# A change to a kernel

A Trainium2 kernel in raw Bass. Each change is traced through the code before it is run; then its result is given, and at the end why.

## The inputs

From the reference program:

~~~python
kernel_name = 'mk_macaron_d1_jaxref_r8_6b4119'
~~~

The reference program's inputs, by name, type and shape:

~~~text
L0_attn_x: float32 [4, 512, 128]
L0_attn_Wq: float32 [64, 64]
L0_attn_Wk: float32 [64, 64]
L0_attn_Wv: float32 [64, 64]
L0_attn_Wo: float32 [128, 64]
L0_attn_bo: float32 [128]
L0_ffn_Wq: float32 [128, 128]
L0_ffn_Wk_c: float32 [128, 32]
L0_ffn_Wv_c: float32 [128, 32]
L0_ffn_Wk: float32 [32, 128]
L0_ffn_Wv: float32 [32, 128]
L0_ffn_Wo: float32 [128, 128]
L0_ffn_W_shared_in: float32 [128, 512]
L0_ffn_W_shared_out: float32 [256, 128]
L0_ffn_W1_shared: float32 [128, 512]
L0_ffn_W2_experts: float32 [8, 256, 128]
L0_ffn_Wg_gate: float32 [128, 2]
L0_ffn_We_gate: float32 [128, 8]
L0_ffn_group_bias: float32 [2]
L0_ffn_expert_bias: float32 [8]
L0_ffn_norm1_w: float32 [128]
L0_ffn_norm2_w: float32 [128]
~~~

## The kernel

This version passes the check below. Parts that the changes do not touch are left out, as marked.

~~~python
from contextlib import ExitStack
import concourse.bass as bass
from concourse import mybir
import numpy as np
F32 = mybir.dt.float32
BF16 = mybir.dt.bfloat16
ALU = mybir.AluOpType
ACT = mybir.ActivationFunctionType
AX = mybir.AxisListType
B, S, C = 4, 512, 128
TT = S // 128
H = 16
HH = H // 2
G4 = H // 4
LAYERS = 3
UNITS = LAYERS * B
E_GRP, EPG = 2, 4
E = E_GRP * EPG
HID = 256
DC = 32
LN_EPS, RMS_EPS = 1e-5, 1e-6
PARTS = 3
COL = 32
VW = 9
ONE_COL = 8
AUG_RING = 3
MAX_RING, EXP_RING = 3, 2
TILES = H * TT
VECTOR_SPLITS = {0}
VECTOR_EXPERTS = {UNITS - 1}
P_RING = 2
def is_ffn(u):
    return u // B != 1
def ffn_index(u):
    return u if u < B else (B if u < 2 * B else u - B)
def before(u):
    return u - 1 if is_ffn(u - 1) else u - 1 - B
def head_dim(u):
    return C // H if is_ffn(u) else C // 2 // H
def product_rows(u):
    return head_dim(u) * PARTS * PARTS
def stack_dmas(u):
    return 2 * PARTS + 1 + (product_rows(u) < product_rows(0))
class Banks:
    def __init__(self):
        self.uses = [0] * (2 + MAX_RING + EXP_RING)
        self.order = list(range(len(self.uses)))
    def take(self, count, free):
        taken = []
        for _ in range(count):
            bank = next(i for i in self.order if i < free)
            self.order.remove(bank)
            self.order.append(bank)
            self.uses[bank] += 1
            taken.append((bank, self.uses[bank] - 1))
        return taken
PREP = {"norm_stats": [5], "norm_apply": [7], "x_transpose": [10], "qk_project": [14, 26], "qk_split": [19, 27],
        "v_project": [16], "stack": [26, 44]}
PREP_SECOND = {"norm_stats": [0], "norm_apply": [10], "x_transpose": [13], "qk_project": [13, 30],
               "qk_split": [26, 43], "v_project": [27], "stack": [28, 62]}
PREP_ATTN = {"norm_stats": [5], "norm_apply": [7], "x_transpose": [11], "qk_project": [14, 26], "qk_split": [22, 40],
             "v_project": [15], "stack": [26, 56]}
POST = {"heads_out": [1, 3, 4, 5], "heads_transpose": [7], "out_project": [9], "rms_stats": [13, 61],
# ... lines 64 to 66 left out
POST_ATTN = {"heads_out": [2, 2, 3, 3], "heads_transpose": [8], "out_project": [10], "attn_out": [12]}
POST_LAST_BUT_ONE = {"heads_out": [3, 3, 5, 5], "heads_transpose": [8], "out_project": [9], "rms_stats": [11, 61],
# ... lines 69 to 71 left out
POST_LAST = {"heads_out": [3, 3, 4, 4], "heads_transpose": [7], "out_project": [8], "rms_stats": [10],
             "rms_apply1": [10], "x1_transpose": [13], "logits": [15], "mlp_up": [14, 18, 23, 27],
             "router": [17, 18, 18, 24, 26, 26, 28, 30], "shared_out": [28],
             "expert": [36, 36, 37, 42, 43, 43, 48, 52]}
MAX_LATE = 15
ROWS_LATE = [5, 5]
WEIGH_LATE = 2
def prep_steps(u):
    at = PREP_SECOND if u == 1 else PREP if is_ffn(u) else PREP_ATTN
    steps = [(at[name][0], (name, u)) for name in ("norm_stats", "norm_apply", "x_transpose")]
    steps += [(at["qk_project"][0], ("qk_project", u, 0)), (at["qk_split"][0], ("qk_split", u, 0)),
              (at["v_project"][0], ("v_project", u)),
              (at["qk_project"][1], ("qk_project", u, 1)), (at["qk_split"][1], ("qk_split", u, 1))]
    return steps + [(at["stack"][qk], ("stack", u, qk)) for qk in range(2)]
def post_steps(u):
    at = POST_LAST if u == UNITS - 1 else POST_LAST_BUT_ONE if u == UNITS - 2 else POST if is_ffn(u) else POST_ATTN
    def several(name):
        return [(place, (name, u, i)) for i, place in enumerate(at[name])]
# ... lines 90 to 100 left out
ONE_BANK = {"x_transpose", "qk_project", "v_project", "heads_transpose", "out_project", "x1_transpose", "logits", "shared_out",
            "expert", "max_rows", "heads_out"}
TWO_BANKS = {"mlp_up"}
def plan():
    order = []
    first_place = -2 * TILES
    places = [[] for _ in range((UNITS + 5) * TILES)]
    def put(place, *step):
        places[place - first_place].append(step)
    for i in range(UNITS * TILES):
        put(i, "exp_scores", i // TILES, i % TILES // 4, i % 4)
    for u in range(UNITS):
        start = (u - 1) * TILES + MAX_LATE
        for m in range(TILES):
            put(start + m, "max_scores", u, m // TT, m % TT)
        for half in range(2):
            end = start + TILES // 2 * (half + 1) - 1
            put(end, "max_parts", u, half)
            put(end + ROWS_LATE[half], "max_rows", u, half)
        for s in range(TILES // 4):
            late = u * TILES + 4 * s + 3 + WEIGH_LATE
            put(late, "weigh_v", u, s)
            if s % TT == TT - 1:
                put(late, "heads_evacuate", u, s // TT)
    for t in range(-2, UNITS + 1):
        side = []
        if 0 <= t - 1:
            side += post_steps(t - 1)
        if t + 2 < UNITS:
            side += prep_steps(t + 2)
        for place, step in side:
            put(t * TILES + place, *step)
    banks = Banks()
    out = []
    max_end = (UNITS - 1) * TILES + MAX_LATE
    exp_end = UNITS * TILES
    for place, steps in enumerate(places, first_place):
        free = 2 + MAX_RING * (place >= max_end) + EXP_RING * (place >= exp_end)
        for step in steps:
            name, u = step[0], step[1]
            use = banks.take(2 if name in TWO_BANKS else 1 if name in ONE_BANK else 0, free)
            out.append((name, u, step[2:], use))
    return out
def macaron(nc, x, w, out):
    steps = plan()
    with ExitStack() as ctx:
        def sb(name, shape, dt=F32):
            return ctx.enter_context(nc.sbuf_tensor(name, shape, dt))
        def sem(name):
            return ctx.enter_context(nc.semaphore(name))
        X = sb("X", [128, B, TT, C])
# ... lines 152 to 158 left out
        q_aug = sb("q_aug", [128, AUG_RING, H, S], BF16)
        k_aug = sb("k_aug", [128, AUG_RING, H, S], BF16)
        v_aug = sb("v_aug", [128, AUG_RING, TT, H * VW])
        maxes = sb("maxes", [128, 2, 2, TT, HH])
        max_rest = sb("max_rest", [128, TT, HH])
        max_parts = sb("max_parts", [128, TT, PARTS, HH], BF16)
        maxT = sb("maxT", [PARTS * HH, S], BF16)
        probs = sb("probs", [128, P_RING, 4, S])
        heads = sb("heads", [128, G4, S])
        denom = sb("denom", [128, TT, H])
# ... lines 169 to 218 left out
        identb = sb("identb", [128, 128], BF16)
        power = sb("power", [128, TT])
        ones_row = sb("ones_row", [PARTS, 1, S], BF16)
        order0 = sb("order0", [128, TT, EPG])
        ps_max = ctx.enter_context(nc.psum_tensor("ps_max", [128, MAX_RING, S], F32))
        ps_exp = ctx.enter_context(nc.psum_tensor("ps_exp", [128, EXP_RING, S], F32))
        ps_out = ctx.enter_context(nc.psum_tensor("ps_out", [128, S], F32))
        ps = ctx.enter_context(nc.psum_tensor("ps", [128, 2, S], F32))
        scratch = nc.dram_tensor("qk_parts", [2, 2, PARTS, C // H, H, S], BF16, kind="Internal").ap()
        scratch_max = nc.dram_tensor("max_parts_rows", [2, PARTS, HH, S], BF16, kind="Internal").ap()
        early_loaded = sem("early_loaded")
        late_loaded = sem("late_loaded")
        x_loaded = sem("x_loaded")
        fused_done = sem("fused_done")
        fused_copied = sem("fused_copied")
        ones_set = sem("ones_set")
        aug_cleared = sem("aug_cleared")
        tables_loaded = sem("tables_loaded")
        identb_set = sem("identb_set")
        x0_loaded = sem("x0_loaded")
# ... lines 239 to 242 left out
        bank_full = [sem(f"bank_full{i}") for i in range(len(spare))]
        bank_free = [sem(f"bank_free{i}") for i in range(len(spare))]
        stats_done = sem("stats_done")
        rstd_done = sem("rstd_done")
# ... lines 247 to 249 left out
        aug_loaded = [sem(f"aug_loaded{i}") for i in range(AUG_RING)]
        max_full = sem("max_full")
        max_done = sem("max_done")
        max_split = sem("max_split")
        maxT_stored = sem("maxT_stored")
        max_loaded = [sem("max_loaded0"), sem("max_loaded1")]
        exp_full = sem("exp_full")
        exp_done = sem("exp_done")
        out_done = sem("out_done")
# ... lines 259 to 291 left out
        EARLY, LATE = 16 * len(early), 16 * len(late)
        scale = float(np.float32(1) / np.sqrt(np.float32(C // H)))
        uses = {(name, u, *args): use for name, u, args, use in steps}
        def pe_done(engine, *step):
            i, n = uses[step][-1]
            engine.wait_ge(bank_full[i], n + 1)
        def stacked(engine, u):
            engine.wait_ge(aug_loaded[u % AUG_RING], 16 * sum(stack_dmas(v) for v in range(u % AUG_RING, u + 1, AUG_RING)))
        def taken(engine, *step):
            for i, n in uses[step]:
                engine.wait_ge(bank_free[i], n + 1)
        block = ctx.enter_context(nc.Block())
        def experts_added(engine, u):
            if u in VECTOR_EXPERTS:
                for t in range(TT):
                    taken(engine, "expert", u, t, 1)
            else:
                engine.wait_ge(expert_added, TT * (ffn_index(u) + 1))
        def split(eng, seq, own_wait, u, qk):
            rows = H * head_dim(u)
            q = qf[0:rows, :]
            taken(eng, "qk_project", u, qk)
            if is_ffn(u):
                seq(eng.tensor_tensor(rope_s[:, :], rope_s[:, :], sinT[:, :], ALU.mult))
                own_wait()
                if u + qk:
                    eng.wait_ge(part_done, PARTS * (2 * u + qk))
                seq(eng.tensor_tensor(q, rope_c[:, :], rope_s[:, :], ALU.add))
                own_wait()
            if u:
                eng.wait_ge(parts_stored[qk], PARTS * 16 * u)
            h, m, l = (parts[0:rows, qk, c, :] for c in range(PARTS))
            n = PARTS * (2 * u + qk)
            eng.tensor_copy(h, q).then_inc(part_done, 1)
            eng.wait_ge(part_done, n + 1)
            seq(eng.tensor_tensor(rest[0:rows, :], q, h, ALU.subtract))
            own_wait()
            eng.tensor_copy(m, rest[0:rows, :]).then_inc(part_done, 1)
            eng.wait_ge(part_done, n + 2)
            eng.tensor_tensor(l, rest[0:rows, :], m, ALU.subtract).then_inc(part_done, 1)
        @block.sync
        def _(sp):
            sp.dma_start(X[:, 0, :, :], x[0].rearrange("(t p) c -> p t c", p=128)).then_inc(x0_loaded, 16)
            for to, of in early[1::2]:
                sp.dma_start(to, of).then_inc(early_loaded, 16)
            for to, of in ((cosT, w["cosT"]), (sinT, w["sinT"])):
                sp.dma_start(to[:, :], of).then_inc(tables_loaded, 16)
            for b in range(1, B):
                sp.dma_start(X[:, b, :, :], x[b].rearrange("(t p) c -> p t c", p=128)).then_inc(x_loaded, 16)
            for to, of in late:
                sp.dma_start(to, of).then_inc(late_loaded, 16)
            for name, u, args, use in steps:
                d, r, f = head_dim(u), u % AUG_RING, ffn_index(u)
                rows = H * d
                if name == "qk_split":
                    qk, = args
                    if u >= 2 and qk == 0:
                        stacked(sp, u - 2)
                    for c in range(PARTS):
                        sp.wait_ge(part_done, PARTS * (2 * u + qk) + c + 1)
                        sp.dma_start(scratch[u % 2, qk, c, 0:d, :, :].rearrange("d h n -> h d n"),
                                     parts[0:rows, qk, c, :]).then_inc(parts_stored[qk], 16)
                elif name == "stack":
                    qk, = args
                    sp.wait_ge(parts_stored[qk], PARTS * 16 * (u + 1))
                    if u < 2:
                        sp.wait_ge(aug_cleared, u + 1)
                    if u >= AUG_RING:
                        sp.wait_ge(exp_full, TILES * (u - AUG_RING + 1))
                    aug = (q_aug, k_aug)[qk]
                    v = scratch[u % 2, qk, :, 0:d, :, :]
                    for s in range(PARTS):
                        of = v if qk else v[s:s + 1].to_broadcast([PARTS, d, H, S])
                        sp.dma_start(aug[PARTS * d * s:PARTS * d * (s + 1), r, :, :], of).then_inc(aug_loaded[r], 16)
                    if qk:
                        p0 = product_rows(u)
                        sp.dma_start(k_aug[p0:p0 + PARTS, r, :, :], ones_row[:, :, :].to_broadcast([PARTS, H, S]))\
                            .then_inc(aug_loaded[r], 16)
                        if p0 < product_rows(0):
                            n = product_rows(0) - p0
                            sp.dma_start(k_aug[p0 + PARTS:p0 + PARTS + n, r, :, :],
                                         k_aug[128 - n:128, r, :, :]).then_inc(aug_loaded[r], 16)
                elif name == "max_rows":
                    half, = args
                    taken(sp, "max_rows", u, half)
                    if u:
                        sp.wait_ge(max_loaded[half], 16 * u)
                    sp.dma_start(scratch_max[half].rearrange("c h n -> (c h) n"), maxT[:, :]).then_inc(maxT_stored, 16)
                    sp.wait_ge(maxT_stored, 16 * (2 * u + half + 1))
                    p0 = product_rows(u)
                    sp.dma_start(q_aug[p0:p0 + PARTS, r, half * HH:(half + 1) * HH, :],
                                 scratch_max[half]).then_inc(max_loaded[half], 16)
                elif name == "unit_out" and u // B == LAYERS - 1:
                    b = u % B
                    sp.wait_ge(x_done, u + 1)
                    sp.dma_start(out[b].rearrange("(t p) c -> p t c", p=128), X[:, b, :, :]).then_inc(stored, 16)
                elif name == "finish":
                    t, = args
                    sp.wait_ge(finished, t + 1)
                    sp.dma_start(out[u % B, t * 128:(t + 1) * 128, :], X[:, u % B, t, :]).then_inc(stored, 16)
            sp.wait_ge(stored, 16 * (B - 1 + TT))
        @block.tensor
        def _(pe):
            def bank(use):
                i, n = use
                if n:
                    pe.wait_ge(bank_free[i], n)
                elif 2 <= i < 2 + MAX_RING:
                    pe.wait_ge(max_done, UNITS * TILES)
                elif i >= 2:
                    pe.wait_ge(exp_done, UNITS * TILES)
                return spare[i]
            pe.wait_ge(early_loaded, EARLY)
            for i in range(2):
                pe.matmul(ps_out[:, i * C:(i + 1) * C], kcT[:, i, :], kv2[:, i, :], start=True, stop=True).then_inc(fused_done, 1)
            for name, u, args, use in steps:
                d, r, b, f, ffn = head_dim(u), u % AUG_RING, u % B, ffn_index(u), is_ffn(u)
                rows = H * d
                if name == "x_transpose":
                    pe.wait_ge(src_done, u + 1)
                    o = bank(use[0])
                    for t in range(TT):
                        mm = pe.transpose(o[0:rows, t * 128:(t + 1) * 128], src[:, b, t, 0:rows], ident[:, :])
                    mm.then_inc(bank_full[use[0][0]], 1)
                elif name == "qk_project":
                    qk, = args
# ... lines 418 to 420 left out
                    pe.matmul(bank(use[0])[0:rows, :], (wq, wk)[qk][:, :] if ffn else awq[:, qk, :], xT[0:rows, :],
                              start=True, stop=True).then_inc(bank_full[use[0][0]], 1)
                elif name == "v_project":
                    taken(pe, "x_transpose", u)
                    o = bank(use[0])
                    wv_ = wv[:, :] if ffn else awq[:, 2, :]
                    for t in range(TT):
                        mm = pe.matmul(o[:, t * rows:(t + 1) * rows], xT[0:rows, t * 128:(t + 1) * 128], wv_,
                                       start=True, stop=True)
                    mm.then_inc(bank_full[use[0][0]], 1)
                elif name == "max_scores":
                    h, qt = args
                    n, k = u * TILES + h * TT + qt, product_rows(u)
                    if h == 0 and qt == 0:
                        stacked(pe, u)
                    if n >= MAX_RING:
                        pe.wait_ge(max_done, n - MAX_RING + 1)
                    pe.matmul(ps_max[:, n % MAX_RING, :], q_aug[0:k, r, h, qt * 128:(qt + 1) * 128],
                              k_aug[0:k, r, h, :], start=True, stop=True).then_inc(max_full, 1)
                elif name == "max_rows":
                    half, = args
                    pe.wait_ge(max_split, 2 * u + half + 1)
                    if u + half == 0:
                        pe.wait_ge(identb_set, 1)
                    o = bank(use[0]).bitcast(BF16)
                    for t in range(TT):
                        mm = pe.transpose(o[0:PARTS * HH, t * 128:(t + 1) * 128],
                                          max_parts[:, t, :, :].rearrange("p c h -> p (c h)"), identb[:, :])
                    mm.then_inc(bank_full[use[0][0]], 1)
                elif name == "exp_scores":
                    s, c = args
                    kt, h = s % TT, 4 * (s // TT) + c
                    n = u * TILES + 4 * s + c
                    if h % HH == 0 and kt == 0:
                        pe.wait_ge(max_loaded[h // HH], 16 * (u + 1))
                    if n >= EXP_RING:
                        pe.wait_ge(exp_done, n - EXP_RING + 1)
                    pe.matmul(ps_exp[:, n % EXP_RING, :], k_aug[:, r, h, kt * 128:(kt + 1) * 128],
                              q_aug[:, r, h, :], start=True, stop=True).then_inc(exp_full, 1)
                elif name == "weigh_v":
                    s, = args
                    g, kt, n = s // TT, s % TT, u * 16 + s
# ... lines 463 to 467 left out
                    for c in range(4):
                        h = 4 * g + c
                        mm = pe.matmul(ps_out[COL * c:COL * c + VW, :], v_aug[:, r, kt, h * VW:(h + 1) * VW],
                                       probs[:, n % P_RING, c, :], start=(kt == 0), stop=(kt == TT - 1))
                    mm.then_inc(out_done, 1)
                elif name == "heads_out":
                    t, = args
# ... lines 475 to 479 left out
                    for g in range(G4):
                        mm = pe.transpose(o[:, g * 128:(g + 1) * 128], heads[:, g, t * 128:(t + 1) * 128], ident[:, :])
                    mm.then_inc(bank_full[use[0][0]], 1)
                elif name == "heads_transpose":
                    taken(pe, "heads_out", u, TT - 1)
                    o = bank(use[0])
                    for t in range(TT):
                        mm = pe.transpose(o[0:rows, t * 128:(t + 1) * 128], attn[:, t, 0:rows], ident[:, :])
                    mm.then_inc(bank_full[use[0][0]], 1)
                elif name == "out_project":
                    taken(pe, "heads_transpose", u)
                    o = bank(use[0])
                    for t in range(TT):
                        mm = pe.matmul(o[:, t * C:(t + 1) * C], attnT[0:rows, t * 128:(t + 1) * 128],
                                       wo[:, :] if ffn else awo[:, :], start=True, stop=True)
                    mm.then_inc(bank_full[use[0][0]], 1)
                elif name == "x1_transpose":
                    pe.wait_ge(x1_done, f + 1)
                    o = bank(use[0])
                    for t in range(TT):
                        mm = pe.transpose(o[:, t * 128:(t + 1) * 128], src[:, b, t, :], ident[:, :])
                    mm.then_inc(bank_full[use[0][0]], 1)
                elif name == "logits":
                    taken(pe, "x1_transpose", u)
# ... lines 504 to 533 left out
        def _(dve):
            own = [0]
            def seq(ins):
                own[0] += 1
                ins.then_inc(dve_seq, 1)
            def own_wait():
                dve.wait_ge(dve_seq, own[0])
            def full(use):
                i, n = use
                dve.wait_ge(bank_full[i], n + 1)
                return spare[i]
            dve.wait_ge(x0_loaded, 16)
            for name, u, args, use in steps:
# ... lines 547 to 563 left out
                elif name == "norm_apply":
                    dve.wait_ge(rstd_done, u + 1)
                    own_wait()
                    dve.wait_ge(stats_done, u + 1)
# ... lines 568 to 577 left out
                elif name == "qk_project" and ffn:
                    qk, = args
                    if u + qk:
                        dve.wait_ge(part_done, PARTS * (2 * u + qk))
                    o = full(use[0])
                    if u + qk == 0:
# ... lines 584 to 588 left out
                elif name == "max_scores":
                    h, qt = args
                    n = u * TILES + h * TT + qt
                    if h == 0 and qt == 0 and u >= 2:
                        dve.wait_ge(max_split, 2 * (u - 1))
                    dve.wait_ge(max_full, n + 1)
                    dve.tensor_reduce(maxes[:, u % 2, h // HH, qt, h % HH:h % HH + 1], ps_max[:, n % MAX_RING, :],
                                      AX.X, ALU.max).then_inc(max_done, 1)
                elif name == "heads_out":
                    t, = args
# ... lines 599 to 631 left out
                elif name == "router":
# ... lines 633 to 636 left out
                    elif k == 4:
                        dve.wait_ge(router_act, f + 1)
                        dve.tensor_reduce(e_sum[:, :, :], ez[:, :, 0:EPG], AX.X, ALU.add).then_inc(router_dve, 1)
                    elif k == 6:
                        dve.wait_ge(router_pool, 4 * f + 3)
# ... lines 642 to 657 left out
                elif name == "expert":
# ... lines 659 to 673 left out
                    else:
# ... lines 675 to 677 left out
                        dve.tensor_tensor(prod[:, n % 2, half, :, :], o,
                                          gate[:, t, half * EPG:(half + 1) * EPG].unsqueeze(2)
                                          .to_broadcast([128, EPG, C]), ALU.mult).then_inc(bank_free[use[0][0]], 1)
                elif name == "rms_apply2":
                    dve.wait_ge(rms_done, 2 * f + 2)
# ... lines 683 to 688 left out
                elif name == "finish":
# ... lines 690 to 693 left out
                    own_wait()
                    dve.tensor_tensor(X[:, b, t, :], X[:, b, t, :], src[:, b, t, :], ALU.add).then_inc(finished, 1)
        @block.scalar
        def _(act):
            def full(use):
                i, n = use
                act.wait_ge(bank_full[i], n + 1)
                return spare[i]
            for to, of in early[0::2]:
                act.dma_start(to, of).then_inc(early_loaded, 16)
            act.wait_ge(early_loaded, EARLY)
            act.activation(identb[:, :], ident[:, :], ACT.Copy).then_inc(identb_set, 1)
            act.wait_ge(ones_set, 1)
            for name, u, args, use in steps:
# ... lines 708 to 714 left out
                elif name == "qk_project" and not ffn:
                    qk, = args
                    act.wait_ge(part_done, PARTS * (2 * u + qk))
                    ins = act.activation(qf[0:rows, :], full(use[0])[0:rows, :], ACT.Copy)
                    ins.then_inc(bank_free[use[0][0]], 1)
                elif name == "v_project":
                    if u >= AUG_RING:
                        act.wait_ge(out_done, 16 * (u - AUG_RING + 1))
                    to = v_aug[:, r, :, :].rearrange("p t (h e) -> p (t h) e", e=VW)[:, :, 0:d]
                    ins = act.activation(to, full(use[0])[:, 0:TT * rows].rearrange("p (m e) -> p m e", e=d), ACT.Copy)
                    ins.then_inc(bank_free[use[0][0]], 1)
                elif name == "max_rows":
                    half, = args
                    if u + half:
                        act.wait_ge(maxT_stored, 16 * (2 * u + half))
                    n = PARTS * HH
                    ins = act.activation(maxT[:, :], full(use[0]).bitcast(BF16)[0:n, 0:S], ACT.Copy)
                    ins.then_inc(bank_free[use[0][0]], 1)
                elif name == "exp_scores":
                    s, c = args
                    n, step = u * TILES + 4 * s + c, u * 16 + s
                    act.wait_ge(exp_full, n + 1)
                    if c == 0 and step >= P_RING:
                        act.wait_ge(out_done, step - P_RING + 1)
                    act.activation(probs[:, step % P_RING, c, :], ps_exp[:, n % EXP_RING, :], ACT.Exp,
                                   scale=scale).then_inc(exp_done, 1)
                elif name == "heads_evacuate":
                    g, = args
                    act.wait_ge(out_done, u * 16 + TT * (g + 1))
                    if u:
                        pe_done(act, "heads_out", u - 1, TT - 1)
                    act.activation(heads[:, g, :], ps_out[:, :], ACT.Copy).then_inc(heads_done, 1)
                elif name == "heads_transpose":
                    if u:
# ... lines 749 to 778 left out
                elif name == "mlp_up":
                    c, = args
                    if f:
                        pe_done(act, *(("shared_out", before(u)) if c < 2 else ("expert", before(u), TT - 1, 1)))
                    act.activation(hidden[:, c, :], full(use[0]), ACT.Tanh, scale=0.5).then_inc(tanh_done, 1)
        @block.gpsimd
        def _(pool):
            own = [0]
            def seq(ins):
                own[0] += 1
                ins.then_inc(pool_seq, 1)
                return ins
            def own_wait():
                pool.wait_ge(pool_seq, own[0])
# ... lines 793 to 802 left out
            for name, u, args, use in steps:
                d, r, b, f, ffn = head_dim(u), u % AUG_RING, u % B, ffn_index(u), is_ffn(u)
                rows = H * d
                if name == "norm_stats":
# ... lines 807 to 809 left out
                    if u:
                        pool.wait_ge(src_done, u)
                    pool.tensor_tensor(rstd[:, :], var_eps[:, :], power[:, :], ALU.pow).then_inc(rstd_done, 1)
                    if u < 2:
                        pool.wait_ge(rstd_done, u + 1)
                        if u == 0:
                            seq(pool.memset(k_aug[64:128, 0:1, :, :].bitcast(F32), 0.0))
                            own_wait()
                            pool.memset(q_aug[64:128, 0:1, :, :].bitcast(F32), 0.0).then_inc(aug_cleared, 1)
                            pool.wait_ge(aug_cleared, 1)
                            seq(pool.memset(k_aug[64:128, 1:, :, :].bitcast(F32), 0.0))
                            own_wait()
                        else:
                            pool.memset(q_aug[64:128, 1:, :, :].bitcast(F32), 0.0).then_inc(aug_cleared, 1)
                            pool.wait_ge(aug_cleared, 2)
                elif name == "qk_split" and u not in VECTOR_SPLITS:
                    split(pool, seq, own_wait, u, *args)
                elif name == "max_parts":
                    half, = args
                    pool.wait_ge(max_done, u * TILES + TILES // 2 * (half + 1))
                    if u + half:
                        pe_done(pool, "max_rows", *((u, 0) if half else (u - 1, 1)))
                    mx = maxes[:, u % 2, half, :, :]
                    h, m, l = (max_parts[:, :, c, :] for c in range(PARTS))
                    seq(pool.tensor_scalar(h, mx, -1.0, None, ALU.mult))
                    own_wait()
                    seq(pool.tensor_tensor(max_rest[:, :, :], mx, h, ALU.add))
                    own_wait()
                    seq(pool.tensor_scalar(m, max_rest[:, :, :], -1.0, None, ALU.mult))
                    own_wait()
                    seq(pool.tensor_tensor(max_rest[:, :, :], max_rest[:, :, :], m, ALU.add))
                    own_wait()
                    pool.tensor_scalar(l, max_rest[:, :, :], -1.0, None, ALU.mult).then_inc(max_split, 1)
                elif name == "rms_stats":
                    which, = args
                    pool.wait_ge(sums_done, 2 * f + which + 1)
# ... lines 846 to 850 left out
                elif name == "router":
                    k, = args
                    wide = [128, TT, EPG]
                    if k == 0:
# ... lines 855 to 867 left out
                        own_wait()
                        pool.tensor_tensor(e_in[:, :, :], e_in[:, :, :], e_tmp[:, :, :], ALU.add).then_inc(router_pool, 1)
                    elif k == 2:
                        pool.wait_ge(router_dve, 3 * f + 1)
# ... lines 872 to 942 left out
_PLAIN = ["ffn_Wq", "ffn_Wo", "ffn_Wk", "ffn_Wv", "ffn_W_shared_in", "ffn_W1_shared", "ffn_W_shared_out",
          "ffn_W2_experts", "ffn_Wg_gate", "ffn_We_gate", "ffn_group_bias", "ffn_expert_bias", "ffn_norm1_w",
          "ffn_norm2_w", "attn_bo"]
_TURNED = ["ffn_Wk_c", "ffn_Wv_c", "attn_Wq", "attn_Wk", "attn_Wv", "attn_Wo"]
def shape_constants():
    dh = C // H
    inv = (1.0 / np.power(np.float32(10000.0), np.arange(0, dh, 2, dtype=np.float32) / np.float32(dh))).astype(np.float32)
    ang = np.arange(S, dtype=np.float32)[:, None] * inv[None, :]
    rows = (np.arange(C) % dh) // 2
    sign = np.where(np.arange(C) % 2 == 0, np.float32(-1), np.float32(1))[:, None]
    out = {"cosT": np.cos(ang).T[rows], "sinT": sign * np.sin(ang).T[rows], "ident": np.eye(128)}
    out = {k: np.ascontiguousarray(v, dtype=np.float32) for k, v in out.items()}
    return out
def kernel(**inputs):
# ... lines 957 to 966 left out
    for name, a in arrays.items():
        feed[f"in_{name}_dram"] = a
        aps[name] = nc.dram_tensor(f"in_{name}_dram", a.shape, mybir.dt.from_np(a.dtype), kind="ExternalInput").ap()
    out = nc.dram_tensor("out_0_dram", (B, S, C), F32, kind="ExternalOutput").ap()
# ... lines 971 to 974 left out
~~~

## The check

Each version is built for the chip and then run in the instruction-level simulator with its race detector on. The run must end, and the outputs must be finite and agree with the reference within bounds. A version can fail by a data race, a semaphore race, a deadlock, NaN or inf, wrong values, a read of memory that it has not written, or a refusal by the build. The simulator fills memory that was never written with NaN and refuses most reads of bytes that still belong to an earlier tile.

## Change 1, to the kernel above

~~~diff
--- before.py
+++ after.py
@@ -29,6 +29,9 @@
 VECTOR_SPLITS = {0}
 VECTOR_EXPERTS = {UNITS - 1}
 P_RING = 2
+PIECES = 4
+STACK_DMAS = 1 + PARTS + 1
+EARLY_UNITS = {0, 1}
 def is_ffn(u):
     return u // B != 1
 def ffn_index(u):
@@ -39,8 +42,19 @@
     return C // H if is_ffn(u) else C // 2 // H
 def product_rows(u):
     return head_dim(u) * PARTS * PARTS
-def stack_dmas(u):
-    return 2 * PARTS + 1 + (product_rows(u) < product_rows(0))
+def stack_pieces(u):
+    return PIECES if u == 0 else 1
+def max_pieces(u):
+    return PIECES if u in EARLY_UNITS else 2
+def piece_heads(u, i):
+    n = H // max_pieces(u)
+    return i * n, n
+def piece_of(u, h):
+    return h // (H // max_pieces(u))
+def max_rows_before(u):
+    return sum(max_pieces(v) for v in range(u))
+def slot_uses(u, i):
+    return sum(i < max_pieces(v) for v in range(u))
 class Banks:
     def __init__(self):
         self.uses = [0] * (2 + MAX_RING + EXP_RING)
@@ -56,8 +70,10 @@
         return taken
 PREP = {"norm_stats": [5], "norm_apply": [7], "x_transpose": [10], "qk_project": [14, 26], "qk_split": [19, 27],
         "v_project": [16], "stack": [26, 44]}
-PREP_SECOND = {"norm_stats": [0], "norm_apply": [10], "x_transpose": [13], "qk_project": [13, 30],
-               "qk_split": [26, 43], "v_project": [27], "stack": [28, 62]}
+PREP_SECOND = {"norm_stats": [52], "norm_apply": [56], "x_transpose": [58], "qk_project": [61, 70],
+               "qk_split": [65, 74], "v_project": [66], "stack": [76, 86]}
+PREP_THIRD = {"norm_stats": [22], "norm_apply": [26], "x_transpose": [28], "qk_project": [31, 42],
+              "qk_split": [35, 46], "v_project": [36], "stack": [52, 62]}
 PREP_ATTN = {"norm_stats": [5], "norm_apply": [7], "x_transpose": [11], "qk_project": [14, 26], "qk_split": [22, 40],
              "v_project": [15], "stack": [26, 56]}
 POST = {"heads_out": [1, 3, 4, 5], "heads_transpose": [7], "out_project": [9], "rms_stats": [13, 61],
@@ -73,11 +89,11 @@
              "rms_apply1": [10], "x1_transpose": [13], "logits": [15], "mlp_up": [14, 18, 23, 27],
              "router": [17, 18, 18, 24, 26, 26, 28, 30], "shared_out": [28],
              "expert": [36, 36, 37, 42, 43, 43, 48, 52]}
-MAX_LATE = 15
-ROWS_LATE = [5, 5]
+MAX_LATE = [36, 36] + [20] * (UNITS - 2)
+ROWS_LATE = 5
 WEIGH_LATE = 2
 def prep_steps(u):
-    at = PREP_SECOND if u == 1 else PREP if is_ffn(u) else PREP_ATTN
+    at = PREP_SECOND if u == 1 else PREP_THIRD if u == 2 else PREP if is_ffn(u) else PREP_ATTN
     steps = [(at[name][0], (name, u)) for name in ("norm_stats", "norm_apply", "x_transpose")]
     steps += [(at["qk_project"][0], ("qk_project", u, 0)), (at["qk_split"][0], ("qk_split", u, 0)),
               (at["v_project"][0], ("v_project", u)),
@@ -110,13 +126,13 @@
     for i in range(UNITS * TILES):
         put(i, "exp_scores", i // TILES, i % TILES // 4, i % 4)
     for u in range(UNITS):
-        start = (u - 1) * TILES + MAX_LATE
+        start = (u - 1) * TILES + MAX_LATE[u]
         for m in range(TILES):
             put(start + m, "max_scores", u, m // TT, m % TT)
-        for half in range(2):
-            end = start + TILES // 2 * (half + 1) - 1
-            put(end, "max_parts", u, half)
-            put(end + ROWS_LATE[half], "max_rows", u, half)
+        for i in range(max_pieces(u)):
+            end = start + TILES // max_pieces(u) * (i + 1) - 1
+            put(end, "max_parts", u, i)
+            put(end + ROWS_LATE, "max_rows", u, i)
         for s in range(TILES // 4):
             late = u * TILES + 4 * s + 3 + WEIGH_LATE
             put(late, "weigh_v", u, s)
@@ -132,7 +148,7 @@
             put(t * TILES + place, *step)
     banks = Banks()
     out = []
-    max_end = (UNITS - 1) * TILES + MAX_LATE
+    max_end = (UNITS - 1) * TILES + MAX_LATE[UNITS - 1]
     exp_end = UNITS * TILES
     for place, steps in enumerate(places, first_place):
         free = 2 + MAX_RING * (place >= max_end) + EXP_RING * (place >= exp_end)
@@ -159,10 +175,10 @@
         q_aug = sb("q_aug", [128, AUG_RING, H, S], BF16)
         k_aug = sb("k_aug", [128, AUG_RING, H, S], BF16)
         v_aug = sb("v_aug", [128, AUG_RING, TT, H * VW])
-        maxes = sb("maxes", [128, 2, 2, TT, HH])
+        maxes = sb("maxes", [128, 2, TT, H])
         max_rest = sb("max_rest", [128, TT, HH])
-        max_parts = sb("max_parts", [128, TT, PARTS, HH], BF16)
-        maxT = sb("maxT", [PARTS * HH, S], BF16)
+        max_parts = sb("max_parts", [128, TT * PARTS * HH], BF16)
+        maxT = sb("maxT", [TT * PARTS * HH, 128], BF16)
         probs = sb("probs", [128, P_RING, 4, S])
         heads = sb("heads", [128, G4, S])
         denom = sb("denom", [128, TT, H])
@@ -224,15 +240,14 @@
         ps_exp = ctx.enter_context(nc.psum_tensor("ps_exp", [128, EXP_RING, S], F32))
         ps_out = ctx.enter_context(nc.psum_tensor("ps_out", [128, S], F32))
         ps = ctx.enter_context(nc.psum_tensor("ps", [128, 2, S], F32))
-        scratch = nc.dram_tensor("qk_parts", [2, 2, PARTS, C // H, H, S], BF16, kind="Internal").ap()
-        scratch_max = nc.dram_tensor("max_parts_rows", [2, PARTS, HH, S], BF16, kind="Internal").ap()
+        scratch = nc.dram_tensor("qk_parts", [2, 2, PARTS * C * S], BF16, kind="Internal").ap()
+        scratch_max = nc.dram_tensor("max_parts_rows", [PIECES, PARTS * HH * S], BF16, kind="Internal").ap()
         early_loaded = sem("early_loaded")
         late_loaded = sem("late_loaded")
         x_loaded = sem("x_loaded")
         fused_done = sem("fused_done")
         fused_copied = sem("fused_copied")
         ones_set = sem("ones_set")
-        aug_cleared = sem("aug_cleared")
         tables_loaded = sem("tables_loaded")
         identb_set = sem("identb_set")
         x0_loaded = sem("x0_loaded")
@@ -252,7 +267,8 @@
         max_done = sem("max_done")
         max_split = sem("max_split")
         maxT_stored = sem("maxT_stored")
-        max_loaded = [sem("max_loaded0"), sem("max_loaded1")]
+        first_loaded = [sem(f"first_loaded{i}") for i in range(PIECES)]
+        max_loaded = [sem(f"max_loaded{i}") for i in range(PIECES)]
         exp_full = sem("exp_full")
         exp_done = sem("exp_done")
         out_done = sem("out_done")
@@ -296,7 +312,18 @@
             i, n = uses[step][-1]
             engine.wait_ge(bank_full[i], n + 1)
         def stacked(engine, u):
-            engine.wait_ge(aug_loaded[u % AUG_RING], 16 * sum(stack_dmas(v) for v in range(u % AUG_RING, u + 1, AUG_RING)))
+            if u == 0:
+                for i in range(PIECES):
+                    engine.wait_ge(first_loaded[i], 16 * STACK_DMAS)
+            else:
+                n = sum(1 for v in range(u % AUG_RING, u + 1, AUG_RING) if v)
+                engine.wait_ge(aug_loaded[u % AUG_RING], 16 * STACK_DMAS * n)
+        def scratch_rows(u, qk):
+            d = head_dim(u)
+            v = scratch[u % 2, qk, 0:PARTS * H * d * S]
+            if qk:
+                return v.rearrange("(d c h n) -> d c h n", d=d, c=PARTS, h=H)
+            return v.rearrange("(c d h n) -> c d h n", d=d, c=PARTS, h=H)
         def taken(engine, *step):
             for i, n in uses[step]:
                 engine.wait_ge(bank_free[i], n + 1)
@@ -349,38 +376,43 @@
                         stacked(sp, u - 2)
                     for c in range(PARTS):
                         sp.wait_ge(part_done, PARTS * (2 * u + qk) + c + 1)
-                        sp.dma_start(scratch[u % 2, qk, c, 0:d, :, :].rearrange("d h n -> h d n"),
+                        to = scratch_rows(u, qk)[:, c, :, :] if qk else scratch_rows(u, qk)[c, :, :, :]
+                        sp.dma_start(to.rearrange("d h n -> h d n"),
                                      parts[0:rows, qk, c, :]).then_inc(parts_stored[qk], 16)
                 elif name == "stack":
                     qk, = args
                     sp.wait_ge(parts_stored[qk], PARTS * 16 * (u + 1))
-                    if u < 2:
-                        sp.wait_ge(aug_cleared, u + 1)
                     if u >= AUG_RING:
                         sp.wait_ge(exp_full, TILES * (u - AUG_RING + 1))
-                    aug = (q_aug, k_aug)[qk]
-                    v = scratch[u % 2, qk, :, 0:d, :, :]
-                    for s in range(PARTS):
-                        of = v if qk else v[s:s + 1].to_broadcast([PARTS, d, H, S])
-                        sp.dma_start(aug[PARTS * d * s:PARTS * d * (s + 1), r, :, :], of).then_inc(aug_loaded[r], 16)
-                    if qk:
-                        p0 = product_rows(u)
-                        sp.dma_start(k_aug[p0:p0 + PARTS, r, :, :], ones_row[:, :, :].to_broadcast([PARTS, H, S]))\
-                            .then_inc(aug_loaded[r], 16)
-                        if p0 < product_rows(0):
-                            n = product_rows(0) - p0
-                            sp.dma_start(k_aug[p0 + PARTS:p0 + PARTS + n, r, :, :],
-                                         k_aug[128 - n:128, r, :, :]).then_inc(aug_loaded[r], 16)
+                    p0, pieces = product_rows(u), stack_pieces(u)
+                    n = H // pieces
+                    for i in range(pieces):
+                        landed = aug_loaded[r] if u else first_loaded[i]
+                        heads_i = slice(i * n, (i + 1) * n)
+                        of = scratch_rows(u, qk)[:, :, heads_i, :]
+                        if qk == 0:
+                            of = of.rearrange("c d h n -> (c d) h n").unsqueeze(1)
+                            sp.dma_start(q_aug[0:p0, r, heads_i, :], of.to_broadcast([PARTS * d, PARTS, n, S]))\
+                              .then_inc(landed, 16)
+                        else:
+                            for s in range(PARTS):
+                                sp.dma_start(k_aug[PARTS * d * s:PARTS * d * (s + 1), r, heads_i, :],
+                                             of.rearrange("d c h n -> (d c) h n")).then_inc(landed, 16)
+                            sp.dma_start(k_aug[p0:p0 + PARTS, r, heads_i, :],
+                                         ones_row[:, :, :].to_broadcast([PARTS, n, S])).then_inc(landed, 16)
                 elif name == "max_rows":
-                    half, = args
-                    taken(sp, "max_rows", u, half)
-                    if u:
-                        sp.wait_ge(max_loaded[half], 16 * u)
-                    sp.dma_start(scratch_max[half].rearrange("c h n -> (c h) n"), maxT[:, :]).then_inc(maxT_stored, 16)
-                    sp.wait_ge(maxT_stored, 16 * (2 * u + half + 1))
+                    i, = args
+                    taken(sp, "max_rows", u, i)
+                    h0, n = piece_heads(u, i)
+                    rows_i = scratch_max[i, 0:PARTS * n * S]
+                    if slot_uses(u, i):
+                        sp.wait_ge(max_loaded[i], 16 * slot_uses(u, i))
+                    sp.dma_start(rows_i.rearrange("(c t q) -> t c q", t=TT, q=128), maxT[0:TT * PARTS * n, :])\
+                        .then_inc(maxT_stored, 16)
+                    sp.wait_ge(maxT_stored, 16 * (max_rows_before(u) + i + 1))
                     p0 = product_rows(u)
-                    sp.dma_start(q_aug[p0:p0 + PARTS, r, half * HH:(half + 1) * HH, :],
-                                 scratch_max[half]).then_inc(max_loaded[half], 16)
+                    sp.dma_start(q_aug[p0:p0 + PARTS, r, h0:h0 + n, :],
+                                 rows_i.rearrange("(c h n) -> c h n", h=n, n=S)).then_inc(max_loaded[i], 16)
                 elif name == "unit_out" and u // B == LAYERS - 1:
                     b = u % B
                     sp.wait_ge(x_done, u + 1)
@@ -431,32 +463,34 @@
                 elif name == "max_scores":
                     h, qt = args
                     n, k = u * TILES + h * TT + qt, product_rows(u)
-                    if h == 0 and qt == 0:
+                    if u == 0 and qt == 0 and h % (H // PIECES) == 0:
+                        pe.wait_ge(first_loaded[h // (H // PIECES)], 16 * STACK_DMAS)
+                    elif h == 0 and qt == 0:
                         stacked(pe, u)
                     if n >= MAX_RING:
                         pe.wait_ge(max_done, n - MAX_RING + 1)
                     pe.matmul(ps_max[:, n % MAX_RING, :], q_aug[0:k, r, h, qt * 128:(qt + 1) * 128],
                               k_aug[0:k, r, h, :], start=True, stop=True).then_inc(max_full, 1)
                 elif name == "max_rows":
-                    half, = args
-                    pe.wait_ge(max_split, 2 * u + half + 1)
-                    if u + half == 0:
+                    i, = args
+                    pe.wait_ge(max_split, max_rows_before(u) + i + 1)
+                    if u + i == 0:
                         pe.wait_ge(identb_set, 1)
-                    o = bank(use[0]).bitcast(BF16)
-                    for t in range(TT):
-                        mm = pe.transpose(o[0:PARTS * HH, t * 128:(t + 1) * 128],
-                                          max_parts[:, t, :, :].rearrange("p c h -> p (c h)"), identb[:, :])
-                    mm.then_inc(bank_full[use[0][0]], 1)
+                    n = TT * PARTS * piece_heads(u, i)[1]
+                    pe.transpose(bank(use[0]).bitcast(BF16)[0:n, 0:128], max_parts[:, 0:n], identb[:, :])\
+                      .then_inc(bank_full[use[0][0]], 1)
                 elif name == "exp_scores":
                     s, c = args
                     kt, h = s % TT, 4 * (s // TT) + c
                     n = u * TILES + 4 * s + c
-                    if h % HH == 0 and kt == 0:
-                        pe.wait_ge(max_loaded[h // HH], 16 * (u + 1))
+                    if h % (H // max_pieces(u)) == 0 and kt == 0:
+                        i = piece_of(u, h)
+                        pe.wait_ge(max_loaded[i], 16 * (slot_uses(u, i) + 1))
                     if n >= EXP_RING:
                         pe.wait_ge(exp_done, n - EXP_RING + 1)
-                    pe.matmul(ps_exp[:, n % EXP_RING, :], k_aug[:, r, h, kt * 128:(kt + 1) * 128],
-                              q_aug[:, r, h, :], start=True, stop=True).then_inc(exp_full, 1)
+                    k = product_rows(u) + PARTS
+                    pe.matmul(ps_exp[:, n % EXP_RING, :], k_aug[0:k, r, h, kt * 128:(kt + 1) * 128],
+                              q_aug[0:k, r, h, :], start=True, stop=True).then_inc(exp_full, 1)
                 elif name == "weigh_v":
                     s, = args
                     g, kt, n = s // TT, s % TT, u * 16 + s
@@ -590,9 +624,9 @@
                     h, qt = args
                     n = u * TILES + h * TT + qt
                     if h == 0 and qt == 0 and u >= 2:
-                        dve.wait_ge(max_split, 2 * (u - 1))
+                        dve.wait_ge(max_split, max_rows_before(u - 1))
                     dve.wait_ge(max_full, n + 1)
-                    dve.tensor_reduce(maxes[:, u % 2, h // HH, qt, h % HH:h % HH + 1], ps_max[:, n % MAX_RING, :],
+                    dve.tensor_reduce(maxes[:, u % 2, qt, h:h + 1], ps_max[:, n % MAX_RING, :],
                                       AX.X, ALU.max).then_inc(max_done, 1)
                 elif name == "heads_out":
                     t, = args
@@ -724,11 +758,11 @@
                     ins = act.activation(to, full(use[0])[:, 0:TT * rows].rearrange("p (m e) -> p m e", e=d), ACT.Copy)
                     ins.then_inc(bank_free[use[0][0]], 1)
                 elif name == "max_rows":
-                    half, = args
-                    if u + half:
-                        act.wait_ge(maxT_stored, 16 * (2 * u + half))
-                    n = PARTS * HH
-                    ins = act.activation(maxT[:, :], full(use[0]).bitcast(BF16)[0:n, 0:S], ACT.Copy)
+                    i, = args
+                    if u + i:
+                        act.wait_ge(maxT_stored, 16 * (max_rows_before(u) + i))
+                    n = TT * PARTS * piece_heads(u, i)[1]
+                    ins = act.activation(maxT[0:n, :], full(use[0]).bitcast(BF16)[0:n, 0:128], ACT.Copy)
                     ins.then_inc(bank_free[use[0][0]], 1)
                 elif name == "exp_scores":
                     s, c = args
@@ -810,36 +844,26 @@
                     if u:
                         pool.wait_ge(src_done, u)
                     pool.tensor_tensor(rstd[:, :], var_eps[:, :], power[:, :], ALU.pow).then_inc(rstd_done, 1)
-                    if u < 2:
-                        pool.wait_ge(rstd_done, u + 1)
-                        if u == 0:
-                            seq(pool.memset(k_aug[64:128, 0:1, :, :].bitcast(F32), 0.0))
-                            own_wait()
-                            pool.memset(q_aug[64:128, 0:1, :, :].bitcast(F32), 0.0).then_inc(aug_cleared, 1)
-                            pool.wait_ge(aug_cleared, 1)
-                            seq(pool.memset(k_aug[64:128, 1:, :, :].bitcast(F32), 0.0))
-                            own_wait()
-                        else:
-                            pool.memset(q_aug[64:128, 1:, :, :].bitcast(F32), 0.0).then_inc(aug_cleared, 1)
-                            pool.wait_ge(aug_cleared, 2)
                 elif name == "qk_split" and u not in VECTOR_SPLITS:
                     split(pool, seq, own_wait, u, *args)
                 elif name == "max_parts":
-                    half, = args
-                    pool.wait_ge(max_done, u * TILES + TILES // 2 * (half + 1))
-                    if u + half:
-                        pe_done(pool, "max_rows", *((u, 0) if half else (u - 1, 1)))
-                    mx = maxes[:, u % 2, half, :, :]
-                    h, m, l = (max_parts[:, :, c, :] for c in range(PARTS))
+                    i, = args
+                    pool.wait_ge(max_done, u * TILES + TILES // max_pieces(u) * (i + 1))
+                    if u + i:
+                        pe_done(pool, "max_rows", *((u, i - 1) if i else (u - 1, max_pieces(u - 1) - 1)))
+                    h0, n = piece_heads(u, i)
+                    mx, left = maxes[:, u % 2, :, h0:h0 + n], max_rest[:, :, 0:n]
+                    split_rows = max_parts[:, 0:TT * PARTS * n].rearrange("p (t c h) -> p t c h", t=TT, c=PARTS)
+                    h, m, l = (split_rows[:, :, c, :] for c in range(PARTS))
                     seq(pool.tensor_scalar(h, mx, -1.0, None, ALU.mult))
                     own_wait()
-                    seq(pool.tensor_tensor(max_rest[:, :, :], mx, h, ALU.add))
-                    own_wait()
-                    seq(pool.tensor_scalar(m, max_rest[:, :, :], -1.0, None, ALU.mult))
-                    own_wait()
-                    seq(pool.tensor_tensor(max_rest[:, :, :], max_rest[:, :, :], m, ALU.add))
-                    own_wait()
-                    pool.tensor_scalar(l, max_rest[:, :, :], -1.0, None, ALU.mult).then_inc(max_split, 1)
+                    seq(pool.tensor_tensor(left, mx, h, ALU.add))
+                    own_wait()
+                    seq(pool.tensor_scalar(m, left, -1.0, None, ALU.mult))
+                    own_wait()
+                    seq(pool.tensor_tensor(left, left, m, ALU.add))
+                    own_wait()
+                    pool.tensor_scalar(l, left, -1.0, None, ALU.mult).then_inc(max_split, 1)
                 elif name == "rms_stats":
                     which, = args
                     pool.wait_ge(sums_done, 2 * f + which + 1)
~~~

### Trace

1. Hunks in the diff's order.
- Constants: `PIECES = 4`, `STACK_DMAS = 5`, `EARLY_UNITS = {0, 1}`.
- Helpers: `stack_pieces`, `max_pieces`, `piece_heads`, `piece_of`, `max_rows_before` and `slot_uses` replace `stack_dmas`.
- Placement: `PREP_SECOND` moves later, `PREP_THIRD` is added, `MAX_LATE` becomes `[36, 36] + [20] * (UNITS - 2)`, and `ROWS_LATE` becomes 5.
- `plan()`: per-unit start for `max_scores`, and `max_parts`/`max_rows` per piece.
- Buffers: `maxes`, `max_parts` and `maxT` are reshaped, and both DRAM scratches are flattened.
- Semaphores: `aug_cleared` goes, `first_loaded[4]` comes, `max_loaded` grows to 4.
- SP: new scratch layout, `stack` by pieces of heads, and `max_rows` by pieces.
- PE: waits on `first_loaded`, one transpose per piece, and `exp_scores` contracting over `product_rows(u) + PARTS` rows.
- DVE, ACT, Pool: indices of `maxes`, `maxT` and `max_parts`; the memsets are removed.

2. Do the q and k rows still pair? Queries are stored as `(c d h n)`, each row repeated PARTS times, so q row (c·d+e)·3+j holds query part c, dim e. Keys are stored as `(d c h n)` and copied for s = 0..2, so row 3·d·s+3·e+j holds key part j, dim e. With c = s the row numbers agree, and all nine products appear. For d = 8 that is 72 rows, for d = 4 it is 36. The merges `(c d)` and `(d c)` stay regular with heads sliced, because the outer stride is the inner count times H·S. This closes.

3. Removed memsets: does anything read rows that nobody writes? `exp_scores` reads `k_aug[0:k]` and `q_aug[0:k]` with k = 75 or 39. Rows 0..p0 come from the stack DMAs, k rows p0..p0+3 from `ones_row`, q rows p0..p0+3 from `max_rows`. `max_scores` reads only `product_rows(u)` rows. The waits that went with `aug_cleared` protected only rows that are no longer read. Closed.

4. Stack counts. Per unit there is one q DMA, three k DMAs and one ones DMA, giving 5 = `STACK_DMAS`. For u = 0 each of the four `first_loaded[i]` gets 1+4 DMAs, which is 80. For u = 3, `stacked` counts v in {0, 3} without 0, so n = 1 and the wait on `aug_loaded[0]` is 80. For u = 11, v in {2, 5, 8, 11} gives 320. All reachable.

5. Scratch reuse. `stacked(sp, u - 2)` runs on SP before the split of u. Stack(0) is placed at -128+44 = -84, split(2) at 35. Stack(1, 1) is placed at -64+86 = 22, split(3) at 64+19 = 83. The stack DMAs are issued earlier in SP's stream than the wait on them, so SP does not block itself.

6. Max pieces. With 4 heads, n = 4·3·4 = 48 columns; with 8 heads, 96. `max_parts` holds 96 columns and `maxT` 96 rows. The transpose writes `[0:n, 0:128]` in bf16: an even, unit-step run, inside one bank. The Trainium skill's PSUM page says such 2-byte transposes put each element at its own address. Its rows are (t c h). The store rearranges `(c t q) -> t c q`, giving rows (c h) of 512 queries, which the load reads as `c h n`. ACT waits for `maxT_stored` of 16·(`max_rows_before(u)` + i), the previous piece's store. Pool waits through `pe_done` for the transpose that read `max_parts`. Closed.

7. `max_loaded` counts. For u = 2, pieces 0 and 1 have slot uses 2, so PE waits for 48, and three DMAs have raised each by then. Slots 2 and 3 are used only by units 0 and 1, with waits of 16 and 32. Consistent. For unit 0, piece 3 ends at place 35 and its `max_rows` is at 40; head 12 of `exp_scores` is at 48. In time.

8. Now the placement of `max_scores`. TILES = 64.
- u = 0: start = -64+36 = -28, places -28..35.
- u = 1: start = 0+36 = 36, places 36..99.
- u = 2: start = 64+20 = 84, places 84..147.
- u = 3: start = 128+20 = 148, places 148..211.
Units 0 and 1 adjoin, as do 2 and 3. Units 1 and 2 overlap on places 84..99. Before the change, a common offset of 15 kept each start exactly 64 after the last, so no overlap arose.

9. Does the code tolerate the overlap? The ring and the counts use `n = u * TILES + h * TT + qt`, which assumes that the scores are issued in order of n. `plan()` puts u in the outer loop and appends per place, and `out` walks the places with no sorting. At place 84 the list therefore has `("max_scores", 1, m=48)` and then `("max_scores", 2, m=0)`; m = 49 of unit 1 comes only at place 85.

10. PE's stream at place 84. For unit 1, m = 48: n = 112, and `pe.wait_ge(max_done, n - MAX_RING + 1)` asks for 110. Scores 0..111 have been issued, so DVE can supply it. For unit 2, m = 0: n = 128, first `stacked(pe, 2)`, whose last stack is placed at 62 and can complete. Then `max_done` must reach 128-3+1 = 126. Only scores n = 0..112 have been issued, so `max_done` can be at most 113.

11. Could any other instruction raise `max_done`? The only printed increment is DVE's `tensor_reduce` in `max_scores`, one each. DVE after n = 112 arrives at (2, 0) and does `dve.wait_ge(max_full, n + 1)`, that is 129. `max_full` stands at 113, raised only by PE's score matmuls. PE waits for 126 of `max_done`, DVE for 129 of `max_full`, and neither moves. Scores 113..127 lie behind both blocked waits in their streams. Both streams follow `steps`, so no timing alters this.

12. Does something fail before place 84? Unit 1's `max_scores` begins at 36, after stack(1) at 22. Its pieces 0 and 1 have `max_rows` at 51+5 = 56 and 67+5 = 72, before heads 0 and 4 of `exp_scores` at 64 and 80. DVE's write to `maxes[:, u % 2]` for units 0 and 1 uses separate halves. In the printed lines up to there, nothing else stands out. Parts of `post_steps` and of the engines are left out, and no claim is made about them.

13. Weighing. The score row pairing, the counts and the buffer reshapes hold. The overlap of units 1 and 2 is certain on every schedule and leaves PE and DVE blocked with counts 113 against 126 and 129. The forecast is a deadlock, met during unit 1, before any output is stored.

Verdict before the run: it deadlocks (chance of passing: 3 in 100).

### Result

The version deadlocked.

~~~text
DeadlockException: Deadlock detected!
simulate(): machine quiescent with 34 timeline(s) still parked — deadlock:
  core 0 I-11262: parked on SemWait { wait: SyncWait { sync_type: semaphore, id: 119, ant_name: Some("bank_free1"), wait_mode: sem_ge_imm, wait_value: Some(16), wait_reg: None }, receive_overhead_ns: 35 }
  core 0 I-1145: parked on SemWait { wait: SyncWait { sync_type: semaphore, id: 135, ant_name: Some("max_done"), wait_mode: sem_ge_imm, wait_value: Some(126), wait_reg: None }, receive_overhead_ns: 29 }
[cut]
~~~

## Trying a fix

Steps 8 to 11 found it: `max_done` at 126 is PE's wait for score 128, unit 2's first, set between scores 112 and 113. The message is cut. Unit 1's scores must fit 48 places, so a span taken from neighbouring `MAX_LATE` entries keeps both offsets.

~~~diff
--- before.py
+++ after.py
@@ -128,8 +128,9 @@
     for u in range(UNITS):
         start = (u - 1) * TILES + MAX_LATE[u]
+        span = TILES + MAX_LATE[min(u + 1, UNITS - 1)] - MAX_LATE[u]
         for m in range(TILES):
-            put(start + m, "max_scores", u, m // TT, m % TT)
+            put(start + m * span // TILES, "max_scores", u, m // TT, m % TT)
         for i in range(max_pieces(u)):
-            end = start + TILES // max_pieces(u) * (i + 1) - 1
+            end = start + (TILES // max_pieces(u) * (i + 1) - 1) * span // TILES
             put(end, "max_parts", u, i)
             put(end + ROWS_LATE, "max_rows", u, i)
~~~

Unit 1 now occupies places 36 to 83 and unit 2 starts at 84, so scores are listed in order of `n`. Unit 1's `max_rows` fall at 52, 64, 76 and 88, before their heads at 64, 80, 96 and 112; every other span remains 64. Some places hold two scores, which the ring waits cover. The shared banks rotate in a slightly different order. The main risk is a later fault that the deadlock hid in left-out lines. Chance of passing: 82 in 100.

The patched version passed the check.

The patched version ran to the end with correct outputs. By the places counted above, score order again follows `n`. It was not run on a chip. It cures the fault and leaves both offsets standing, giving up unit 1's even spacing of one score per place and moving its `max_parts` and `max_rows` earlier. The try's "must fit 48 places" is one place too strict: `plan()` appends unit 1 before unit 2 at each place, so unit 1's last score could also stand at place 84. The `end` hunk was not tested alone. `span` covers every unit, so no other place needs mending.

## Why change 1 failed

The deciding rule comes from the code: the ring slot `n % MAX_RING` and both score thresholds take `n` as the count of scores already listed, so the list must hold scores in rising `n`. Before the change, one `MAX_LATE` for all units kept starts exactly `TILES` apart.

A chip would hang as well (not run): the Trainium skill's page on debugging hangs names unsatisfiable semaphore waits as a cause.

The trace in hindsight. Steps 8 to 11 decided it, and recounted they hold. The run of the patched version bears them out, since it changes only the placement of scores and their pieces.

Step 11 passes over DVE's earlier `max_split` wait at unit 2, which asks for 4, the pieces of unit 0; it can be met, so the finding stands.

Step 3 is inexact: the removed memsets cleared partitions 64 to 127, and rows 64 to 74 are still read in units with d = 8. The wait on `aug_cleared` also kept the clearing ahead of the stack DMAs into those rows. With the memsets gone nothing clears them, and the DMAs write every row that is read, so its conclusion stands.

Step 12 left the hidden lines open; no second fault showed. The closings on row pairing, scratch and `max_loaded` agree with the patched version, which passed with those lines unchanged.

To carry over. When a static schedule gives each unit its own start offset, check that the merged list still holds the steps in the order of the global running index wherever ring slots and semaphore thresholds are computed from that index. Two units may share a place if the earlier unit is listed first there and has none of these steps left at later places.
